# A change to a kernel

A Trainium2 kernel in raw Bass. Each change is traced through the code before it is run; then its result is given, and at the end why.

## The inputs

The reference program's inputs, by name, type and shape:

~~~text
L0_attn_x: float32 [8, 256, 128]
L0_attn_W_in: float32 [4, 128, 776]
L0_attn_conv_w: float32 [4, 512, 4]
L0_attn_conv_b: float32 [4, 512]
L0_attn_dt_bias: float32 [4, 8]
L0_attn_A_log: float32 [4, 8]
L0_attn_D: float32 [4, 8]
L0_attn_gate_norm_w: float32 [4, 256]
L0_attn_W_out: float32 [4, 256, 128]
L0_attn_block_norm_w: float32 [4, 128]
L0_attn_final_norm_w: float32 [128]
L0_ffn_router_w: float32 [128, 16]
L0_ffn_gate_w: float32 [16, 128, 64]
L0_ffn_up_w: float32 [16, 128, 64]
L0_ffn_down_w: float32 [16, 64, 128]
L0_ffn_shared_gate_w: float32 [128, 128]
L0_ffn_shared_up_w: float32 [128, 128]
L0_ffn_shared_down_w: float32 [128, 128]
L0_c: float32 [8, 128]
L0_wmod: float32 [128, 768]
L1_attn_w_qkv: float32 [128, 384]
L1_attn_b_qkv: float32 [384]
L1_attn_w_proj: float32 [128, 128]
L1_attn_b_proj: float32 [128]
L1_ffn_router_w: float32 [128, 16]
L1_ffn_wg_r: float32 [16, 128, 32]
L1_ffn_wu_r: float32 [16, 128, 32]
L1_ffn_wd_r: float32 [16, 32, 128]
L1_ffn_wg_s: float32 [2, 128, 64]
L1_ffn_wu_s: float32 [2, 128, 64]
L1_ffn_wd_s: float32 [2, 64, 128]
L1_c: float32 [8, 128]
L1_wmod: float32 [128, 768]
~~~

## The kernel

This version passes the check below. Parts that the changes do not touch are left out, as marked.

~~~python
from contextlib import ExitStack
import concourse.bass as bass
from concourse import mybir
P = 128
F32 = mybir.dt.float32
BF16 = mybir.dt.bfloat16
U32 = mybir.dt.uint32
ALU = mybir.AluOpType
ACT = mybir.ActivationFunctionType
AX = mybir.AxisListType
BATCH, SEQ, DM = 8, 256, 128
CHUNK = 128
CHUNKS = BATCH * SEQ // CHUNK
UNIT = 512
UC = UNIT // CHUNK
UNITS = BATCH * SEQ // UNIT
LAYERS = 4
# ... lines 18 to 22 left out
FREE = 1
EXPERTS, AH, AD = 16, 16, 8
PCW, PCB, PGW, PBN, PD_, PDTB, PA_, PLEN = 0, 16, 20, 22, 23, 25, 33, 41
def program(nc, x, W_in, conv_w, conv_b, dt_bias, A_log, D, gate_norm_w, W_out, block_norm_w, final_norm_w,
            c0, wmod0, c1, wmod1, router0, gate0, up0, down0, sgate0, sup0, sdown0, w_qkv, b_qkv, w_proj, b_proj,
            router1, gate1, up1, down1, sgate1, sup1, sdown1, out):
    with ExitStack() as whole:
        sb, sem = allocators(nc, whole)
        bank = [whole.enter_context(nc.psum_tensor(f"bank{i}", [P, 512], F32)) for i in range(8)]
        shared = Shared(sb, sem)
# ... lines 33 to 45 left out
def allocators(nc, ctx):
    def sb(name, shape, dt=F32):
        return ctx.enter_context(nc.sbuf_tensor(name, shape, dt))
    def sem(name):
        return ctx.enter_context(nc.semaphore(name))
    return sb, sem
class Moe:
    def __init__(self, sb, name, f, norm, mod, gate_bc):
# ... lines 54 to 58 left out
        self.gate = sb(f"{name}_gate", [P, self.groups, P])
# ... lines 60 to 62 left out
class Shared:
    def __init__(self, sb, sem):
# ... lines 65 to 79 left out
        self.s_w2 = sem("s_w2")
def mamba(nc, ctx, bank, shared, x, W_in, conv_w, conv_b, dt_bias, A_log, D, gate_norm_w, W_out, block_norm_w,
          final_norm_w, c0, wmod0, c1, wmod1, later):
    if True:
        sb, sem = allocators(nc, ctx)
# ... lines 85 to 93 left out
        wi_all = sb("wi_all", [P, LAYERS, DPROJ])
        wo_all = sb("wo_all", [P, LAYERS, 2, DM])
        par = sb("par", [P, LAYERS, PLEN])
# ... lines 97 to 110 left out
        hnT = sb("hnT", [P, UNIT])
        cv = [sb(f"cv{g}", [P, UNIT]) for g in range(4)]
        feat = [[sb(f"feat{p}_{g}", [P, UNIT]) for g in range(4)] for p in range(2)]
        sz = [sb(f"sz{p}", [P, 2, UNIT]) for p in range(2)]
# ... lines 115 to 117 left out
        ct = sb("ct", [P, 2, UC * HEADS])
        cp = sb("cp", [P, UC, P], BF16)
        edec = sb("edec", [P, UC, HEADS])
        cTs = [sb(f"cTs{p}", [P, UNIT], BF16) for p in range(2)]
        dtx = [sb(f"dtx{p}", [P, UC, DI]) for p in range(2)]
        dtxd = [sb(f"dtxd{p}", [P, 2, DI]) for p in range(2)]
        Btok = [sb(f"Btok{p}", [P, 2, NS]) for p in range(2)]
        Gs = [sb(f"Gs{p}", [P, UC, CHUNK]) for p in range(2)]
        Ssb = sb("Ssb", [P, 2, DI])
# ... lines 127 to 133 stand in the diff
        pa_w, pa_r = [sem("pa_w0"), sem("pa_w1")], [sem("pa_r0"), sem("pa_r1")]
        pd_w, pd_r = [sem("pd_w0"), sem("pd_w1")], [sem("pd_r0"), sem("pd_r1")]
        pg_w, pg_r = sem("pg_w"), sem("pg_r")
        pm_w, pm_r = sem("pm_w"), sem("pm_r")
        (s_ld, s_x, s_const, s_setup, s_par, s_mod, s_modps, s_h0, s_ms, s_rs, s_hn, s_acc, s_feat, s_v, s_e,
         s_a, s_cp, s_diff, s_edec, s_dtxd, s_y, s_M, s_yt, s_yo, s_g, s_gsq, s_ssq, s_ms2, s_rs2, s_wa, s_wb, s_hend, s_out) = (
# ... lines 140 to 147 stand in the diff
        bns = sb("bns", [P, CHUNKS, 6])
        bna = sb("bna", [P, CHUNKS, 2])
        lnt = sb("lnt", [P, CHUNKS, DM])
        gtmp = sb("gtmp", [P, 4, BATCH])
        def bcsrc(j):
            return (modt[:, 0, :], mod[0][:, 0, :], modt[:, 1, :], mod[0][:, 5, :], mod[1][:, 2, :], mod[1][:, 5, :])[j]
        NPAR = 5 * LAYERS + 2 + HEADS
        LOADS = 4 + 2 * LAYERS + NPAR
        ctx.enter_context(nc.allow_non_contiguous_dma(reason="a few small vectors, laid over partitions"))
        block = ctx.enter_context(nc.Block())
        @block.sync
        def _(sp):
            for free in (*pd_r, s_y):
                sp.sem_inc(free, FREE)
# ... lines 162 to 166 left out
            for l in range(LAYERS):
                sp.dma_start(wi_all[:, l, :], W_in[l]).then_inc(s_ld, 16)
                sp.dma_start(wo_all[:, l, :, :], W_out[l].rearrange("(q p) d -> p q d", q=2)).then_inc(s_ld, 16)
            for l in range(LAYERS):
# ... lines 171 to 185 left out
            late = [
                (m0.router[:], router0), (m1.router[:], router1),
                (m0.gate[:, 0:r0, :].rearrange("p g (e f) -> p (g e) f", f=m0.f), gate0.rearrange("e h f -> h e f")),
                (m0.up[:, 0:r0, :].rearrange("p g (e f) -> p (g e) f", f=m0.f), up0.rearrange("e h f -> h e f")),
                (m0.down[:, 0:r0, :], down0.rearrange("(g e) f d -> (e f) g d", g=r0)),
                (m0.gate[:, r0, :], sgate0), (m0.up[:, r0, :], sup0), (m0.down[:, r0, :], sdown0),
# ... lines 192 to 196 left out
                (m1.gate[:, 0:r1, :].rearrange("p g (e f) -> p (g e) f", f=m1.f), gate1.rearrange("e h f -> h e f")),
                (m1.up[:, 0:r1, :].rearrange("p g (e f) -> p (g e) f", f=m1.f), up1.rearrange("e h f -> h e f")),
                (m1.down[:, 0:r1, :], down1.rearrange("(g e) f d -> (e f) g d", g=r1)),
                (m1.gate[:, r1, :].rearrange("p (n f) -> p n f", n=2), sgate1.rearrange("n h f -> h n f")),
# ... lines 201 to 208 left out
        def _(g):
            for t, v in ((ident, 0.0), (identb, 0.0), (ones, 1.0), (triu, 1.0), (maskneg, 0.0), (selh, 0.0),
                         (selq, 0.0), (mhalf, -0.5), (cp, 0.0), (shared.moe0.sel, 0.0), (shared.moe1.sel, 0.0),
                         (shared.selm, 0.0)):
                last = nc.gpsimd.memset(t[:], v)
            last.then_inc(s_setup, 1)
# ... lines 215 to 223 left out
            for k in range(PARTS):
                nc.gpsimd.affine_select(out=selh[:], in_=selh[:], compare_op=ALU.not_equal, fill=1.0, base=-HEADS * k,
                                        pattern=[[-1, HEADS], [0, P]], channel_multiplier=1)
                last = nc.gpsimd.affine_select(out=selq[:], in_=selq[:], compare_op=ALU.not_equal, fill=1.0,
# ... lines 228 to 233 left out
                last = nc.gpsimd.affine_select(out=shared.selm[:], in_=shared.selm[:], compare_op=ALU.not_equal,
                                               fill=-1.0, base=-(AH // 4) * k, pattern=[[-1, AH // 4], [0, P]],
                                               channel_multiplier=1)
                last.then_inc(s_setup, 1)
# ... lines 238 to 243 left out
            def A(m):
                at(g, s_ms, 1, m, 1)
                nc.gpsimd.tensor_tensor(rs[:], ms[:], mhalf[:, 0:UC], ALU.pow).then_inc(s_rs, 1)
            def A2(m, p):
                g.wait_ge(pa_r[0], m * 5 + BASE + 5)
                at(g, s_edec, 1, m, 1)
                src = dtx[p][:].rearrange("p (b i) (h d) -> p b i h d", i=2, h=HEADS)[:, :, 0]
                dst = dtxd[p][:].rearrange("p b (h d) -> p b h d", h=HEADS)
                e = edec[:].rearrange("p (b i) h -> p b i h", i=2)[:, :, 0]
                for b in range(2):
                    ins = nc.gpsimd.tensor_tensor(dst[:, b], src[:, b], e[:, b, :, None].to_broadcast([P, HEADS, HD]),
# ... lines 255 to 260 stand in the diff
                at(g, s_yo, 1, n, 1)
                g.wait_ge(pa_r[0], n * 5 + 4 + BASE)
                nc.gpsimd.tensor_tensor(yt[:], yt[:], sz[p][:], ALU.mult).then_inc(s_g, 1)
# ... lines 264 to 287 stand in the diff
        @block.tensor
        def _(pe):
            pe.wait_ge(s_mod, 1)
            for i in range(2):
                for j in range(6):
                    ins = pe.matmul(PY[i][:, j * BATCH:(j + 1) * BATCH], wmod[i][:, j, :], cT[i][:],
                                    start=True, stop=True)
                ins.then_inc(s_modps, 1)
# ... lines 296 to 309 left out
                pe.wait_ge(pa_r[b], m * 5 + k // 2 + BASE)
                return PA[b], pa_w[b]
            def A1(m):
                bk, w = pa_turn(m, 0)
                at(pe, s_hn, 1, m, 1)
                for c in range(UC):
                    ins = pe.transpose(bk[:, c * P:(c + 1) * P], hn[:, c, :], ident[:])
                ins.then_inc(w, 1)
# ... lines 318 to 327 stand in the diff
                ins.then_inc(pm_w, 1)
            def proj(m, k, off):
                bk, w = pa_turn(m, k)
                pe.matmul(bk[:], wi[:, off:off + P], hnT[:], start=True, stop=True).then_inc(w, 1)
            def xproj(m, g):
                proj(m, 1 + g, XOFF + g * P)
            def zproj(m, q):
                proj(m, 5 + q, ZOFF + q * P)
# ... lines 336 to 341 stand in the diff
                at(pe, s_cp, 1, m, 1)
                at(pe, pm_r, 3, m, 2)
                dst = PM[:, 0:UNIT // 2].bitcast(BF16)
                for c in range(UC):
                    ins = pe.transpose(dst[:, c * P:(c + 1) * P], cp[:, c, :], identb[:])
                ins.then_inc(pm_w, 1)
            def A3(m, p):
                f = feat[p]
# ... lines 350 to 362 left out
                at(pe, pg_r, 4, m, 0)
# ... lines 364 to 366 left out
                ins.then_inc(pg_w, 1)
            def S(n, p):
                pe.wait_ge(pa_r[1], n * 5 + BASE + 5)
                at(pe, s_dtxd, 1, n, 1)
                at(pe, pg_r, 4, n, 1)
# ... lines 372 to 374 left out
                ins.then_inc(pg_w, 1)
            def inter(n, p):
                at(pe, pg_r, 4, n, 2)
                for b in range(2):
                    cs = slice((2 * b + 1) * P, (2 * b + 2) * P)
                    for q in range(2):
                        k = 2 * b + q
                        ins = pe.matmul(PG[:, k * P:(k + 1) * P], Ssb[:, b, q * P:(q + 1) * P], feat[p][3][:, cs],
# ... lines 383 to 390 stand in the diff
                        k = 2 * b + q
                        ins = pe.matmul(PDk[0][:, k * P:(k + 1) * P], selq[:, q, :], cTs[p][:, cs],
                                        start=True, stop=True)
                ins.then_inc(pd_w[0], 1)
# ... lines 395 to 404 stand in the diff
                    pe.matmul(bk[:, r * P:(r + 1) * P], selh[:, 4 * q + r, :], cTs[p][:, cs],
                              start=False, stop=False, skip_group_check=True)
                ins = pe.matmul(bk[:], cTs[p][:, cs], negsel[:, 4 * q:4 * q + 4, :].rearrange("k h t -> k (h t)"),
                                start=False, stop=True)
                ins.then_inc(pd_w[q], 1)
            def y(n, p, i):
                c, q = i // 2, i % 2
                at(pe, s_M, 8, n, i + 1)
                if i == 0 and not first(n):
                    at(pe, s_yt, 1, n - 1, 1)
                for r in range(4):
                    h = 4 * q + r
# ... lines 417 to 423 stand in the diff
                for c in range(UC):
                    cs = slice(c * P, (c + 1) * P)
# ... lines 426 to 434 stand in the diff
                        ins = pe.matmul(PM[:, c:c + 1], gsq[:, q, cs], ones[:, 0:1],
                                        start=(q == 0), stop=(q == 1))
                ins.then_inc(s_ssq, 1)
            pe.wait_ge(s_wa, 1)
            A1(0)
            dt(0)
            for g in range(4):
                xproj(0, g)
            cum(0)
# ... lines 444 to 484 stand in the diff
                for u in range(1, UNITS):
                    step(l, u)
# ... lines 487 to 495 stand in the diff
            for i in range(2):
                ins = nc.scalar.activation(cT[i][:], cT[i][:], ACT.Silu)
            ins.then_inc(s_mod, 1)
            nc.scalar.activation(par[:, :, PA_:PA_ + 8], par[:, :, PA_:PA_ + 8], ACT.Exp).then_inc(s_par, 1)
            for k in range(12):
                half = k % 2
                act.wait_ge(pa_w[half], k // 2 + 1)
                nc.scalar.activation(bc[k // 2][:, 4 * half:4 * half + 4, :].rearrange("p b d -> p (b d)"),
                                     PA[half][:], ACT.Identity).then_inc(pa_r[half], 1)
            def hnT_copy(m):
                act.wait_ge(pa_w[0], m * 5 + BASE + 1)
                nc.scalar.activation(hnT[:], PA[0][:], ACT.Identity).then_inc(pa_r[0], 1)
            def tap(m, g):
                b, k = (1 + g) % 2, (1 + g) // 2
                if not first(m):
                    at(act, s_feat, 4, m - 1, g + 1)
                if g == 0:
                    act.wait_ge(s_wa, layer_of[0] + 1)
                act.wait_ge(pa_w[b], m * 5 + k + BASE + 1)
                nc.scalar.activation(cv[g][:], PA[b][:], ACT.Identity, bias=pla[:, PCB + g:PCB + g + 1],
                                     scale=pla[:, PCW + 4 * g + 3:PCW + 4 * g + 4]).then_inc(s_acc, 1)
# ... lines 517 to 525 left out
            def tail(m, p):
                act.wait_ge(pa_w[1], m * 5 + 5 + BASE)
                nc.scalar.activation(Btok[p][:].rearrange("p b n -> p (b n)"), PA[1][:, 0:2 * NS],
                                     ACT.Identity).then_inc(pa_r[1], 1)
                at(act, pg_w, 4, m, 1)
                nc.scalar.activation(Gs[p][:].rearrange("p c t -> p (c t)"), PG[:], ACT.Identity).then_inc(pg_r, 1)
            def expv(m):
                at(act, s_v, 1, m, 1)
                nc.scalar.activation(va[2][:], va[1][:], ACT.Exp, scale=-1.0).then_inc(s_e, 1)
            def expd(m):
                at(act, s_dtxd, 1, m, 0)
# ... lines 537 to 556 stand in the diff
            hnT_copy(0)
            expv(0)
            for g in range(4):
                tap(0, g)
            expd(0)
            silus(0, 0)
            tail(0, 0)
# ... lines 564 to 583 stand in the diff
                    tail(n + 1, 1 - p)
            step(0, 0)
            with act.Fori(0, LAYERS - 1) as l:
                for u in range(1, UNITS):
                    step(l, u)
# ... lines 589 to 599 stand in the diff
                cS.link(V.tensor_copy(mod[i][:].rearrange("p j b -> p (j b)"), PY[i][:, 0:6 * BATCH]))
            for i in range(2):
                for j in (2, 5):
                    cS.link(V.tensor_scalar(gtmp[:, 0, :], mod[i][:, j, :], 0.0, 2.0, ALU.is_ge, ALU.mult))
                    cS.link(V.scalar_tensor_tensor(gtmp[:, 1, :], mod[i][:, j, :], -1.0, mod[i][:, j, :],
                                                   ALU.mult, ALU.max))
                    cS.link(V.tensor_scalar(gtmp[:, 1, :], gtmp[:, 1, :], 0.25, None, ALU.max))
                    cS.link(V.scalar_tensor_tensor(mod[i][:, j, :], gtmp[:, 0, :], -1.0, gtmp[:, 1, :],
                                                   ALU.add, ALU.mult))
            cS.link(V.tensor_scalar(modt[:, 0, :], mod[0][:, 1, :], 1.0, None, ALU.add))
# ... lines 610 to 612 left out
            def layer_norm(k):
                for c in range(CHUNKS):
                    ins = V.bn_stats(bns[:, c, :], x_tok[:, c, :])
                cS.link(ins)
                for c in range(CHUNKS):
                    ins = V.bn_aggr(bna[:, c, :], bns[:, c, :])
                cS.link(ins)
# ... lines 620 to 624 left out
                cS.link(ins)
# ... lines 626 to 631 left out
            cS.link(V.tensor_tensor(v4(h_tok), v4(lnt), brow(bc[0]), ALU.mult))
            cS.link(V.tensor_tensor(v4(h_tok), v4(h_tok), brow(bc[1]), ALU.add))
            def fold_a(l):
                if not first(l):
                    v.wait_ge(pa_w[0], l * UNITS * 5 - 1 + BASE)
                    at(v, s_acc, 16, l, 0)
                V.tensor_copy(pla[:], par[:, l, :]).then_inc(s_par, 1)
                v.wait_ge(s_par, 2 * l + 2)
                V.tensor_scalar(wi[:], wi_all[:, l, :], pla[:, PBN:PBN + 1], None, ALU.mult).then_inc(s_wa, 1)
            def fold_b(l):
                V.tensor_copy(plb[:], par[:, l, :]).then_inc(s_par, 1)
                v.wait_ge(s_par, 2 * l + 3)
                for q in range(2):
                    ins = V.tensor_scalar(wo[:, q, :], wo_all[:, l, q, :], plb[:, PGW + q:PGW + q + 1], None, ALU.mult)
# ... lines 646 to 659 stand in the diff
                for c in range(UC):
                    ins = V.tensor_scalar(hn[:, c, :], h_tok[:, hs + c, :], rs[:, c:c + 1], None, ALU.mult)
                ins.then_inc(s_hn, 1)
            ch = lambda t: t.rearrange("p (c h) -> p c h", h=HEADS)
            def dt_bias_add(m):
                at(v, pm_w, 3, m, 1)
                V.tensor_tensor(ch(va[0][:]), ch(PM[:, 0:UC * HEADS]),
                                pla[:, None, PDTB:PDTB + 8].to_broadcast([P, UC, HEADS]), ALU.add).then_inc(pm_r, 1)
                at(v, pm_r, 3, m, 1)
                V.scalar_tensor_tensor(va[1][:], va[0][:], -1.0, va[0][:], ALU.mult, ALU.max).then_inc(s_v, 1)
            def softplus(m):
                e, s, s2, p = va[2][:], va[4][:], va[5][:], va[6][:]
                at(v, s_e, 1, m, 1)
                cA.link(V.tensor_scalar(va[3][:], e, 2.0, None, ALU.add))
                cA.link(V.reciprocal(va[3][:], va[3][:]))
                cA.link(V.tensor_tensor(s, e, va[3][:], ALU.mult))
                cA.link(V.tensor_tensor(s2, s, s, ALU.mult))
                cA.link(V.tensor_scalar(p, s2, 1.0 / 15, None, ALU.mult))
                for k in (13, 11, 9, 7, 5, 3):
                    cA.link(V.scalar_tensor_tensor(p, p, 1.0 / k, s2, ALU.add, ALU.mult))
                cA.link(V.scalar_tensor_tensor(p, p, 1.0, s, ALU.add, ALU.mult))
                cA.link(V.tensor_scalar(va[0][:], va[0][:], 0.0, None, ALU.max))
                cA.link(V.scalar_tensor_tensor(dts[:].rearrange("p c h -> p (c h)"), p, 2.0, va[0][:],
# ... lines 683 to 686 left out
            def split(m):
                at(v, pm_w, 3, m, 2)
                cA.link(V.tensor_copy(ct[:].rearrange("p k c -> p (k c)"), PM[:, 0:2 * UC * HEADS]))
                v.sem_inc(pm_r, 1)
                r = va[3][:]
                split3(V, cA.link, [cp[:, :, k * HEADS:(k + 1) * HEADS] for k in range(PARTS)], ch(ct[:, 0, :]),
                       ch(r)).then_inc(s_cp, 1)
                V.tensor_tensor(va[7][:], ct[:, 1, :], ct[:, 0, :], ALU.subtract).then_inc(s_diff, 1)
            def cT_copy(m, p):
                at(v, pm_w, 3, m, 3)
                V.tensor_copy(cTs[p][:], PM[:, 0:UNIT // 2].bitcast(BF16)).then_inc(pm_r, 1)
            def taps(m, g):
                b, k = (1 + g) % 2, (1 + g) // 2
                at(v, s_acc, 4, m, g + 1)
                src = PA[b][:].rearrange("p (b t) -> p b t", b=2)
                acc = cv[g][:].rearrange("p (b t) -> p b t", b=2)
                for s in (1, 2, 3):
                    j = PCW + 4 * g + 3 - s
                    ins = V.scalar_tensor_tensor(acc[:, :, s:], src[:, :, :SEQ - s], pla[:, j:j + 1], acc[:, :, s:],
                                                 ALU.mult, ALU.add)
                    if s < 3:
                        cA.link(ins)
                    else:
                        ins.then_inc(pa_r[b], 1)
            def dtx_(m, p):
                for j in range(2):
                    b, k = (7 + j) % 2, (7 + j) // 2
                    v.wait_ge(pa_w[b], m * 5 + k + BASE + 1)
                    V.tensor_tensor(dtx[p][:, 2 * j:2 * j + 2, :].rearrange("p c (h d) -> p (c h) d", h=HEADS),
                                    PA[b][:].rearrange("p (c d) -> p c d", d=HD),
                                    dts[:, 2 * j:2 * j + 2, :].rearrange("p c h -> p (c h)")[:, :, None]
                                    .to_broadcast([P, 2 * HEADS, HD]), ALU.mult).then_inc(pa_r[b], 1)
                cA.end()
            def M(n, p, i):
# ... lines 721 to 740 stand in the diff
                                                 ALU.mult, ALU.add)
                ins.then_inc(s_yt, 1)
            def meansq(n):
                at(v, s_ssq, 1, n, 1)
                V.tensor_scalar(ms2[:], PM[:, 0:UC], 1.0 / DI, EPS, ALU.mult, ALU.add).then_inc(s_ms2, 1)
            def residual(n, hs, turn):
                cB.start(n)
                at(v, s_rs2, 1, n, 1)
                v.wait_ge(pg_w, turn + 1)
                for c in range(UC):
                    ins = V.scalar_tensor_tensor(h_tok[:, hs + c, :], PG[:, c * P:(c + 1) * P], rs2[:, c:c + 1],
                                                 h_tok[:, hs + c, :], ALU.mult, ALU.add)
                cB.link(ins)
                v.sem_inc(pg_r, 1)
                cB.end()
# ... lines 756 to 761 stand in the diff
                taps(0, g)
            split(0)
# ... lines 764 to 813 stand in the diff
            cS.link(V.tensor_reduce(lnv[:], lnt[:], AX.X, ALU.add))
            v.wait_ge(s_h0, 2)
            cS.link(V.tensor_scalar(lnv[:], lnv[:], 1.0 / DM, EPS, ALU.mult, ALU.add))
            v.sem_inc(s_h0, 3)
            v.wait_ge(s_h0, 6)
            for c in range(CHUNKS):
                ins = V.scalar_tensor_tensor(lnt[:, c, :], h_tok[:, c, :], lnv[:, c:c + 1], bc[2][:, c // 2, :],
                                             ALU.mult, ALU.mult)
            cS.link(ins)
            V.tensor_tensor(x_tok[:], x_tok[:], lnt[:], ALU.add).then_inc(s_out, 1)
            v.wait_ge(s_out, 1)
class Norm:
    def __init__(self, nc, sb, sem, shared, mod, j, bk, w, r, per, tag, keep=False):
# ... lines 827 to 831 left out
        self.xn, self.hT = sb(f"{tag}_xn", [P, UC, DM]), sb(f"{tag}_hT", [P, UNIT])
        self.modu = sb(f"{tag}_modu", [P, 2, BATCH if keep else 2])
        self.s_var, self.s_rstd, self.s_xn, self.s_mod = (sem(f"{tag}_{n}") for n in ("var", "rstd", "xn", "mod"))
# ... lines 835 to 837 left out
    def stats(self, v, u, link, units=1):
# ... lines 839 to 843 left out
        to = seqs if self.keep else slice(0, 2)
# ... lines 845 to 858 left out
    def gpsimd(self, g, u, units=1, turn=None):
        g.wait_ge(self.s_var, u + 1 if turn is None else turn)
# ... lines 861 to 863 left out
    def tensor(self, pe, u, turn=None):
        pe.wait_ge(self.s_xn, u + 1)
        pe.wait_ge(self.r, (u * self.per if turn is None else turn) + FREE)
# ... lines 867 to 869 left out
    def scalar(self, act, u, turn=None):
        act.wait_ge(self.s_mod, u + 1 if turn is None or first(u) else 2)
        act.wait_ge(self.w, (u * self.per if turn is None else turn) + 1)
# ... lines 873 to 882 left out
def mixture(nc, ctx, bank, shared, mo, tag):
    sb, sem0 = allocators(nc, ctx)
    sem = lambda n: sem0(f"{tag}_{n}")
    PGate, PUp, PCo, PAcc, PM = bank[0:2], bank[2:4], bank[4:6], bank[6], bank[7]
    s_mix, s_down, s_lg, s_ex, s_co, s_chain, s_end = (sem(n) for n in "s_mix s_down s_lg s_ex s_co s_chain s_end".split())
    gate_w, gate_r = [sem("gate_w0"), sem("gate_w1")], [sem("gate_r0"), sem("gate_r1")]
    up_w, up_r = [sem("up_w0"), sem("up_w1")], [sem("up_r0"), sem("up_r1")]
    co_w, co_r = [sem("co_w0"), sem("co_w1")], [sem("co_r0"), sem("co_r1")]
    acc_w, acc_r, pm_w, pm_r = sem("acc_w"), sem("acc_r"), sem("pm_w"), sem("pm_r")
# ... lines 892 to 895 left out
    norm = Norm(nc, sb, sem, shared, mo.mod, 3, PM, pm_w, pm_r, PMT, tag)
# ... lines 897 to 907 left out
    coT = sb(f"{tag}_coT", [P, UNIT], BF16)
    sg = [sb(f"{tag}_sg{i}", [P, UNIT]) for i in range(2)]
    it = [sb(f"{tag}_it{i}", [P, UNIT]) for i in range(2)]
# ... lines 911 to 913 left out
    def _(sp):
        for free in (*gate_r, *up_r, *co_r, acc_r, pm_r, s_down):
            sp.sem_inc(free, FREE)
# ... lines 917 to 921 left out
    def _(pe):
        def gate_up(u, g):
            b = g % 2
            for bk, w, r, wt_ in ((PGate[b], gate_w[b], gate_r[b], mo.gate), (PUp[b], up_w[b], up_r[b], mo.up)):
# ... lines 926 to 939 left out
        with pe.Fori(0, UNITS) as u:
            norm.tensor(pe, u)
            pe.wait_ge(pm_r, u * PMT + 1 + FREE)
# ... lines 943 to 949 left out
            pe.wait_ge(pm_r, u * PMT + 2 + FREE)
            dst = PM[:, 0:UNIT // 2].bitcast(BF16)
# ... lines 952 to 955 left out
            pe.wait_ge(pm_r, u * PMT + 3 + FREE)
# ... lines 957 to 976 left out
    def _(v):
# ... lines 978 to 980 left out
        ch = Chain(v, s_chain, LN_LINKS + 15 + (4 if mo.norm else 0) + R + 1)
        link = ch.link
        v.wait_ge(shared.s_w2, 16 * shared.late)
        with v.Fori(0, UNITS) as u:
# ... lines 985 to 988 left out
            v.sem_inc(pm_r, 1)
# ... lines 990 to 1016 left out
            V.tensor_copy(coT[:], PM[:, 0:UNIT // 2].bitcast(BF16)).then_inc(pm_r, 1)
            for g in range(G):
# ... lines 1019 to 1022 left out
                if g < R:
# ... lines 1024 to 1027 left out
                    v.sem_inc(co_r[b], 1)
                    v.sem_inc(s_mix, 1)
                else:
                    V.tensor_tensor(it[b][:], sg[b][:], PUp[b][:], ALU.mult).then_inc(up_r[b], 1)
                    v.wait_ge(up_r[b], u * turns[b] + g // 2 + 1 + FREE)
                    v.sem_inc(s_mix, 1)
            residual(v, V, link, u, shared, mo.gate_bc, res, PAcc, s_down, (u + 1) * G + FREE, acc_r, u + 1)
            ch.end()
def residual(v, V, link, u, shared, gate_bc, res, bk, s_done, value, r, r_value, bias=None):
    v.wait_ge(s_done, value)
    acc = bk[:].rearrange("p (c d) -> p c d", d=DM)
    if bias is not None:
        link(V.tensor_tensor(res[:], acc, bias[:, None, :].to_broadcast([P, UC, DM]), ALU.add))
        acc = res[:]
    for b in range(2):
        ins = V.tensor_tensor(res[:, 2 * b:2 * b + 2, :], acc[:, 2 * b:2 * b + 2, :],
                              gate_bc[:, 2 * u + b, None, :].to_broadcast([P, 2, DM]), ALU.mult)
    ins.then_inc(r, 1)
    v.wait_ge(r, r_value + FREE)
    x = shared.x_tok[:, bass.ds(u * UC, UC), :]
    link(V.tensor_tensor(x, x, res[:], ALU.add))
def attention(nc, ctx, bank, shared):
    sb, sem = allocators(nc, ctx)
    PS, PT, PO, PX, PZ = bank[0:2], bank[2:4], bank[4:6], bank[6], bank[7]
    ps_w, ps_r = [sem("ps_w0"), sem("ps_w1")], [sem("ps_r0"), sem("ps_r1")]
    pt_w, pt_r = [sem("pt_w0"), sem("pt_w1")], [sem("pt_r0"), sem("pt_r1")]
    px_w, px_r, pz_w, pz_r = sem("px_w"), sem("px_r"), sem("pz_w"), sem("pz_r")
    po_r = [sem("po_r0"), sem("po_r1")]
    s_zero, s_par, s_vn, s_vp, s_mp, s_pv, s_on, s_qs, s_ks, s_chain, s_gchain = (
        sem(f"at_{n}") for n in "zero par vn vp mp pv on qs ks chain gchain".split())
    s_st = [sem("at_st0"), sem("at_st1")]
# ... lines 1059 to 1066 left out
    norm = Norm(nc, sb, sem, shared, shared.mod[1], 0, PX, px_w, px_r, XT, "at", keep=True)
    hT = norm.hT
    wq = sb("wq", [P, 2, DM])
    qk = [sb("qT", [P, UNIT]), sb("kT", [P, UNIT])]
    parts = sb("parts", [P, 2 * PARTS, UNIT], BF16)
# ... lines 1072 to 1084 left out
    on = sb("on", [P, 2, DM])
# ... lines 1086 to 1088 left out
    def turn(eng, g, h):
# ... lines 1090 to 1092 left out
    def _(sp):
        for free in (*ps_r, *pt_r, *po_r, px_r, pz_r):
            sp.sem_inc(free, FREE)
# ... lines 1096 to 1109 left out
    def _(g):
# ... lines 1111 to 1127 left out
        ch = Chain(g, s_gchain, 2 * 4)
        ch.start(0)
        for b in range(2):
            g.wait_ge(px_r, 3 + FREE)
            ch.link(split_k(0, b, ch.link))
            g.sem_inc(s_ks, 1)
# ... lines 1134 to 1137 left out
        with g.Fori(0, UNITS - 1) as u:
            ch.start(u + 1)
            for b in range(2):
# ... lines 1141 to 1144 left out
                g.sem_inc(s_ks, 1)
# ... lines 1146 to 1150 left out
    def _(pe):
        def scores(n, g, h):
            i, bk, before = turn(pe, g, h)
# ... lines 1154 to 1169 left out
        def scores_T(n, g, h):
            i, bk, before = turn(pe, g, h)
# ... lines 1172 to 1223 left out
        def segment(n, g, nn, gg, x, before, out=None, more=True):
            for h in range(GH):
# ... lines 1226 to 1230 left out
                elif h == 2:
                    maxima(n, g, 1)
                elif h == 5:
                    weigh(n, g, 0)
                elif h == 6 and gg is not None:
                    maxima(nn, gg, 0)
                if g == 1 and more:
                    if h == 2:
                        norm.tensor(pe, n + 1, x)
                    elif h in (4, 6):
                        project(x, (h - 4) // 2)
                if g == 2 and more and h == 0:
                    project(x - 4, 2)
                if out is not None:
                    if h in (2, 4):
                        turn_o(*out, h // 2 - 1, x)
                    elif h == 6:
# ... lines 1248 to 1266 left out
        segment(u, 1, u, 2, x, (u, 0), more=False)
        segment(u, 2, u, 3, x, (u, 1), (u, 0), more=False)
        segment(u, 3, u, None, x, (u, 2), more=False)
# ... lines 1270 to 1275 left out
    def _(act):
# ... lines 1277 to 1290 left out
        def segment(n, g, x, before=None, after=None, out=None, more=True):
            for h in range(GH):
                i, bk, earlier = turn(act, g, h)
# ... lines 1294 to 1302 left out
                if g == 1 and more:
                    if h == 3:
                        norm.scalar(act, n + 1, x)
                    elif h in (5, 7):
# ... lines 1307 to 1322 left out
        segment(u, 1, x, (u, 0), x, more=False)
        segment(u, 2, x, (u, 1), None, (u, 0), more=False)
        segment(u, 3, x, (u, 2), x + 2, more=False)
# ... lines 1326 to 1328 left out
    def _(v):
# ... lines 1330 to 1333 left out
        def release_q(n, b):
            v.wait_ge(pt_w[1], (n - 1) * AH + (b + 1) * GH)
            v.sem_inc(s_qs, 1)
        def reduce(n, g, h):
            i, bk, before = turn(v, g, h)
# ... lines 1339 to 1341 left out
        def maxima(n, g, q, link):
            v.wait_ge(ps_r[1], n * AH + (g * GH + (q + 1) * QH) // 2 + FREE)
            if not (g == 0 and q == 0 and isinstance(n, int)):
# ... lines 1345 to 1349 left out
        def add_bias(x):
# ... lines 1351 to 1354 left out
            v.sem_inc(s_vn, 1)
        def normalise(n, b, c, x, link):
# ... lines 1357 to 1362 left out
            v.sem_inc(s_on, 1)
# ... lines 1364 to 1372 left out
        def segment(n, g, nn, gg, x, link, out=None, more=False):
            for h in range(GH):
# ... lines 1375 to 1380 left out
                elif h == 6 and gg is not None:
                    maxima_T(nn, gg, 0)
                if out is not None:
                    if h in (2, 4):
                        normalise(*out, h // 2 - 1, x, link)
                    elif h == 7:
                        add(*out, x, link)
                if more:
                    if g == 1 and h == 0:
                        norm.scale(v, n + 1, 2)
                    elif g == 1 and h == 7:
# ... lines 1392 to 1395 left out
                    elif g == 2 and h == 0:
                        v.wait_ge(s_vp, 2 * n + 2)
                        add_bias(x - 4)
                    elif g == 3 and h == 6:
                        v.wait_ge(s_st[1], (n + 1) * LOADS)
                        split_q(1, link)
                    elif g == 0 and h == 0:
# ... lines 1403 to 1410 left out
        ch = Chain(v, s_chain, LEAD)
# ... lines 1412 to 1418 left out
        for b in range(2):
            split_q(b, ch.link)
            v.sem_inc(s_qs, 1)
# ... lines 1422 to 1430 left out
        ch = Chain(v, s_chain, BODY, LEAD)
        with v.Fori(0, UNITS - 1) as u:
            x = u * XT + LEADX
            ch.start(u)
            segment(u, 1, u, 2, x, ch.link, more=True)
            segment(u, 2, u, 3, x + 4, ch.link, (u, 0), more=True)
            segment(u, 3, u + 1, 0, x, ch.link, more=True)
            segment(u + 1, 0, u + 1, 1, x + 8, ch.link, (u, 1), more=True)
# ... lines 1439 to 1446 left out
        add(u, 1, x + 4, ch.link)
def store(nc, ctx, shared, out):
    s_out = ctx.enter_context(nc.semaphore("s_store"))
    block = ctx.enter_context(nc.Block())
    @block.sync
    def _(sp):
        sp.dma_start(out.rearrange("b (i p) d -> p (b i) d", p=P), shared.x_tok[:]).then_inc(s_out, 16)
        sp.wait_ge(s_out, 16)
# ... lines 1455 to 1461 stand in the diff
    def start(self, n):
        self.n, self.k = n, 0
    def link(self, ins):
        self.k += 1
        ins.then_inc(self.sem, 1)
        self.eng.wait_ge(self.sem, self.n * self.per + self.base + self.k)
    def end(self):
        assert self.k == self.per, self.k
# ... lines 1470 to 1493 left out
~~~

## The check

Each version is built for the chip and then run in the instruction-level simulator with its race detector on. The run must end, and the outputs must be finite and agree with the reference within bounds. A version can fail by a data race, a semaphore race, a deadlock, NaN or inf, wrong values, a read of memory that it has not written, or a refusal by the build. The simulator fills memory that was never written with NaN and refuses most reads of bytes that still belong to an earlier tile.

## Change 1, to the kernel above

~~~diff
--- before.py
+++ after.py
@@ -127,7 +127,7 @@
         Ei = sb("Ei", [P, 2, 2, CHUNK])
         yi = sb("yi", [P, 2, 2, CHUNK])
         eb = [sb(f"eb{i}", [P, 4, CHUNK]) for i in range(2)]
-        yt = sb("yt", [P, 2, UNIT])
+        yts = [sb(f"yt{p}", [P, 2, UNIT]) for p in range(2)]
         gsq = sb("gsq", [P, 2, UNIT])
         ms2 = sb("ms2", [P, UC])
         rs2 = sb("rs2", [P, UC])
@@ -140,8 +140,11 @@
             sem(n) for n in ("s_ld s_x s_const s_setup s_par s_mod s_modps s_h0 s_ms s_rs s_hn s_acc s_feat s_v "
                              "s_e s_a s_cp s_diff s_edec s_dtxd s_y s_M s_yt s_yo s_g s_gsq s_ssq s_ms2 s_rs2 s_wa s_wb s_hend "
                              "s_out").split())
-        dchA, dchB, dchS = sem("dchA"), sem("dchB"), sem("dchS")
+        dchA, dchB, dchP, dchS = sem("dchA"), sem("dchB"), sem("dchP"), sem("dchS")
         BASE = 6
+        def pd_turn(i):
+            c, q = i // 2, i % 2
+            return c if q == 1 or c == 0 else c + 1
         def at(eng, s, per, n, m):
             eng.wait_ge(s, n * per + m)
         lnv = sb("lnv", [P, CHUNKS])
@@ -255,6 +258,7 @@
                                                   ALU.mult)
                 ins.then_inc(s_dtxd, 1)
             def gate(n, p):
+                yt = yts[p]
                 at(g, s_yt, 1, n, 1)
                 odd = yt[:].rearrange("p q (b i t) -> p q b i t", b=2, i=2)[:, :, :, 1, :]
                 nc.gpsimd.tensor_tensor(odd, odd, yi[:].rearrange("p b q t -> p q b t"), ALU.add).then_inc(s_yo, 1)
@@ -264,24 +268,23 @@
             def C(n):
                 at(g, s_ms2, 1, n, 1)
                 nc.gpsimd.tensor_tensor(rs2[:], ms2[:], mhalf[:, 0:UC], ALU.pow).then_inc(s_rs2, 1)
-            def step(n, p, more=True):
-                if not first(n):
-                    gate(n - 1, 1 - p)
-                if more:
-                    A(n + 1)
+            def step(n, p, more=True, more2=True):
                 if not first(n):
                     C(n - 1)
+                gate(n, p)
+                if more2:
+                    A(n + 2)
                 if more:
                     A2(n + 1, 1 - p)
             A(0)
+            A(1)
             A2(0, 0)
             step(0, 0)
             with g.Fori(0, LAYERS - 1) as l:
                 for u in range(1, UNITS + 1):
                     step(l * UNITS + u, u % 2)
             for u in range(1, UNITS):
-                step((LAYERS - 1) * UNITS + u, u % 2, u < UNITS - 1)
-            gate(LAYERS * UNITS - 1, 1)
+                step((LAYERS - 1) * UNITS + u, u % 2, u < UNITS - 1, u < UNITS - 2)
             C(LAYERS * UNITS - 1)
             g.wait_ge(s_h0, 5)
             nc.gpsimd.tensor_tensor(lnv[:], lnv[:], mhalf[:], ALU.pow).then_inc(s_h0, 1)
@@ -318,10 +321,6 @@
             def dt(m):
                 pe.wait_ge(pa_r[0], m * 5 + BASE + 1)
                 at(pe, pm_r, 3, m, 0)
-                if isinstance(m, int) and m < 3:
-                    pass
-                else:
-                    at(pe, s_ms2, 1, m - 3, 1)
                 for c in range(UC):
                     ins = pe.matmul(PM[:, c * HEADS:(c + 1) * HEADS], hnT[:, c * P:(c + 1) * P],
                                     wi[:, DTOFF:DPROJ], start=True, stop=True)
@@ -336,6 +335,8 @@
             def cum(m):
                 at(pe, s_a, 1, m, 1)
                 at(pe, pm_r, 3, m, 1)
+                if not (isinstance(m, int) and m < 2):
+                    at(pe, s_ms2, 1, m - 2, 1)
                 pe.matmul(PM[:, 0:UC * HEADS], triu[:], av[:], start=True, stop=True)
                 pe.matmul(PM[:, UC * HEADS:2 * UC * HEADS], ones[:], av[:], start=True, stop=True).then_inc(pm_w, 1)
             def cTr(m):
@@ -383,8 +384,7 @@
                                         start=True, stop=True)
                 ins.then_inc(pg_w, 1)
             def Einter(n, p):
-                at(pe, pm_r, 3, n, 3)
-                at(pe, pd_r[0], 5, n, 0 + FREE)
+                at(pe, pd_r[0], 5, n, 1 + FREE)
                 for b in range(2):
                     cs = slice((2 * b + 1) * P, (2 * b + 2) * P)
                     for q in range(2):
@@ -395,10 +395,9 @@
             def decay(n, p, i):
                 c, q = i // 2, i % 2
                 cs = slice(c * P, (c + 1) * P)
-                if q == 0:
-                    at(pe, pd_r[0], 5, n, 1 + c + FREE)
-                else:
-                    at(pe, pd_r[1], 4, n, c + FREE)
+                if i == 0:
+                    at(pe, pm_r, 3, n, 3)
+                at(pe, pd_r[q], 5 - q, n, pd_turn(i) + FREE)
                 bk = PDk[q]
                 pe.matmul(bk[:], identb[:], maskneg[:].rearrange("p h t -> p (h t)"), start=True, stop=False)
                 for r in range(4):
@@ -417,7 +416,8 @@
                     ins = pe.matmul(PY[q][32 * r:32 * r + 32, c * P:(c + 1) * P],
                                     dtx[p][:, c, h * HD:(h + 1) * HD], eb[q][:, r, :], start=True, stop=True)
                 ins.then_inc(s_y, 1)
-            def outp(n, l, turn):
+            def outp(n, p, l, turn):
+                yt = yts[p]
                 at(pe, s_g, 1, n, 1)
                 pe.wait_ge(pg_r, turn)
                 at(pe, s_wb, 1, l, 1)
@@ -426,9 +426,9 @@
                     for q in range(2):
                         ins = pe.matmul(PG[:, cs], yt[:, q, cs], wo[:, q, :], start=(q == 0), stop=(q == 1))
                 ins.then_inc(pg_w, 1)
-            def sumsq(n, m):
+            def sumsq(n, turn):
                 at(pe, s_gsq, 1, n, 1)
-                at(pe, pm_r, 3, m, 3)
+                pe.wait_ge(pm_r, turn)
                 for c in range(UC):
                     cs = slice(c * P, (c + 1) * P)
                     for q in range(2):
@@ -444,41 +444,46 @@
             cTr(0)
             zproj(0, 0)
             zproj(0, 1)
+            decay(0, 0, 0)
+            decay(0, 0, 1)
             A3(0, 0)
             def step(l, u, more=True):
                 n, p = l * UNITS + u, u % 2
-                Einter(n, p)
                 for i in range(8):
-                    decay(n, p, i)
                     if i == 0:
                         S(n, p)
+                        Einter(n, p)
+                        if more:
+                            A1(n + 1)
                     elif i == 1:
                         inter(n, p)
-                    if more:
-                        if i == 1:
-                            A1(n + 1)
-                        elif i == 2:
+                        if more:
                             if u == UNITS - 1:
                                 pe.wait_ge(s_wa, l + 2)
                             dt(n + 1)
-                        elif i in (3, 4, 5, 6):
-                            xproj(n + 1, i - 3)
+                    elif i == 2:
+                        if first(n):
+                            pe.wait_ge(pg_r, 3)
+                            pe.sem_inc(pg_w, 1)
+                        else:
+                            outp(n - 1, 1 - p, l if u > 0 else l - 1, n * 4 + 3)
+                    elif i == 3 and not first(n):
+                        sumsq(n - 1, (n + 1) * 3 + 1 if more else n * 3 + 3)
+                    if more:
+                        if i in (2, 3, 4, 5):
+                            xproj(n + 1, i - 2)
                         if i == 5:
                             cum(n + 1)
                         elif i == 7:
                             cTr(n + 1)
-                    if i >= 1:
-                        y(n, p, i - 1)
-                y(n, p, 7)
+                    y(n, p, i)
+                    if i < 6:
+                        decay(n, p, i + 2)
                 if more:
                     zproj(n + 1, 0)
                     zproj(n + 1, 1)
-                if first(n):
-                    pe.sem_inc(pg_w, 1)
-                else:
-                    outp(n - 1, l if u > 0 else l - 1, n * 4 + 3)
-                    sumsq(n - 1, n + 1 if more else n)
-                if more:
+                    decay(n + 1, 1 - p, 0)
+                    decay(n + 1, 1 - p, 1)
                     A3(n + 1, 1 - p)
             step(0, 0)
             with pe.Fori(0, LAYERS - 1) as l:
@@ -487,9 +492,9 @@
                 step(l + 1, 0)
             for u in range(1, UNITS):
                 step(LAYERS - 1, u, u < UNITS - 1)
-            outp(LAYERS * UNITS - 1, LAYERS - 1, LAYERS * UNITS * 4)
+            outp(LAYERS * UNITS - 1, 1, LAYERS - 1, LAYERS * UNITS * 4)
             pe.wait_ge(s_ms2, LAYERS * UNITS - 1)
-            sumsq(LAYERS * UNITS - 1, LAYERS * UNITS - 1)
+            sumsq(LAYERS * UNITS - 1, LAYERS * UNITS * 3)
         @block.scalar
         def _(act):
             act.wait_ge(s_ld, 16 * LOADS)
@@ -537,20 +542,18 @@
                 at(act, s_diff, 1, m, 1)
                 nc.scalar.activation(edec[:].rearrange("p c h -> p (c h)"), va[7][:], ACT.Exp).then_inc(s_edec, 1)
             def Eint(n):
-                at(act, pd_w[0], 5, n, 1)
+                at(act, pd_w[0], 5, n, 2)
                 nc.scalar.activation(Ei[:].rearrange("p b q t -> p (b q t)"), PDk[0][:], ACT.Exp).then_inc(pd_r[0], 1)
             def Scopy(n):
                 at(act, pg_w, 4, n, 2)
                 nc.scalar.activation(Ssb[:].rearrange("p b d -> p (b d)"), PG[:], ACT.Identity).then_inc(pg_r, 1)
             def E(n, i):
                 c, q = i // 2, i % 2
-                if q == 0:
-                    at(act, pd_w[0], 5, n, 2 + c)
-                else:
-                    at(act, pd_w[1], 4, n, 1 + c)
+                at(act, pd_w[q], 5 - q, n, pd_turn(i) + 1)
                 at(act, s_y, 8, n, max(i - 1, 0) + FREE)
                 nc.scalar.activation(eb[q][:].rearrange("p h t -> p (h t)"), PDk[q][:], ACT.Exp).then_inc(pd_r[q], 1)
-            def square(n):
+            def square(n, p):
+                yt = yts[p]
                 at(act, s_g, 1, n, 1)
                 nc.scalar.activation(gsq[:], yt[:], ACT.Square).then_inc(s_gsq, 1)
             layer_of = [0]
@@ -564,20 +567,20 @@
             def step(l, u, more=True):
                 n, p = l * UNITS + u, u % 2
                 layer_of[0] = l + 1 if u == UNITS - 1 else l
-                Eint(n)
                 for i in range(8):
                     E(n, i)
                     if i == 0:
                         Scopy(n)
-                    elif i == 3 and not first(n):
-                        square(n - 1)
+                        Eint(n)
+                        if more:
+                            hnT_copy(n + 1)
+                    elif i == 1 and not first(n):
+                        square(n - 1, 1 - p)
                     if more:
-                        if i == 1:
-                            hnT_copy(n + 1)
-                        elif i == 2:
+                        if i == 2:
                             expv(n + 1)
-                        elif i >= 4:
-                            tap(n + 1, i - 4)
+                        if i in (3, 4, 5, 6):
+                            tap(n + 1, i - 3)
                 if more:
                     expd(n + 1)
                     silus(n + 1, 1 - p)
@@ -589,11 +592,11 @@
                 step(l + 1, 0)
             for u in range(1, UNITS):
                 step(LAYERS - 1, u, u < UNITS - 1)
-            square(LAYERS * UNITS - 1)
+            square(LAYERS * UNITS - 1, 1)
         @block.vector
         def _(v):
             V = nc.vector
-            cA, cB, cS = Chain(v, dchA, KA), Chain(v, dchB, KB), Chain(v, dchS, 0)
+            cA, cB, cP, cS = Chain(v, dchA, KA), Chain(v, dchB, KB), Chain(v, dchP, KP), Chain(v, dchS, 0)
             cS.start(0)
             for i in range(2):
                 v.wait_ge(s_modps, i + 1)
@@ -646,14 +649,15 @@
                 ins.then_inc(s_wb, 1)
                 v.wait_ge(s_wb, l + 1)
             def A1a(m, hs):
-                cA.start(m)
+                cP.start(m)
                 for c in range(UC):
                     ins = V.tensor_tensor_reduce(out=sq[:, c, :], in0=h_tok[:, hs + c, :], in1=h_tok[:, hs + c, :],
                                                  scale=1.0, scalar=0.0, op0=ALU.mult, op1=ALU.add,
                                                  accum_out=ss[:, c:c + 1])
-                cA.link(ins)
+                cP.link(ins)
                 V.tensor_scalar(ms[:], ss[:], 1.0 / DM, EPS, ALU.mult, ALU.add).then_inc(s_ms, 1)
             def A1b(m, hs):
+                cA.start(m)
                 if not first(m):
                     v.wait_ge(pa_w[0], m * 5 - 4 + BASE)
                 at(v, s_rs, 1, m, 1)
@@ -721,20 +725,18 @@
                 c, q = i // 2, i % 2
                 if i == 0:
                     at(v, pg_r, 4, n, 1)
-                if q == 0:
-                    at(v, pd_r[0], 5, n, 2 + c + FREE)
-                else:
-                    at(v, pd_r[1], 4, n, 1 + c + FREE)
+                at(v, pd_r[q], 5 - q, n, pd_turn(i) + 1 + FREE)
                 V.tensor_tensor(eb[q][:], eb[q][:], Gs[p][:, c, None, :].to_broadcast([P, 4, CHUNK]),
                                 ALU.mult).then_inc(s_M, 1)
             def yinter(n):
                 if not first(n):
                     at(v, s_yo, 1, n - 1, 1)
                 at(v, pg_w, 4, n, 3)
-                at(v, pd_r[0], 5, n, 1 + FREE)
+                at(v, pd_r[0], 5, n, 2 + FREE)
                 V.tensor_tensor(yi[:].rearrange("p b q t -> p (b q t)"), PG[:], Ei[:].rearrange("p b q t -> p (b q t)"),
                                 ALU.mult).then_inc(pg_r, 1)
             def gate(n, p):
+                yt = yts[p]
                 for q in range(2):
                     at(v, s_y, 8, n, 7 + q + FREE)
                     ins = V.scalar_tensor_tensor(yt[:, q, :], feat[p][q][:], plb[:, PD_ + q:PD_ + q + 1], PY[q][:],
@@ -756,6 +758,7 @@
             fold_a(0)
             A1a(0, 0)
             A1b(0, 0)
+            A1a(1, UC)
             dt_bias_add(0)
             softplus(0)
             for g in range(4):
@@ -764,50 +767,51 @@
             cT_copy(0, 0)
             dtx_(0, 0)
             fold_b(0)
-            def step(l, u, more=True):
+            def step(l, u, more=True, more2=True):
                 n, p = l * UNITS + u, u % 2
-                if not first(n):
-                    gate(n - 1, 1 - p)
-                if more:
-                    if u == UNITS - 1:
-                        fold_a(l + 1)
-                    A1a(n + 1, (u + 1) % UNITS * UC)
+                if more and u == UNITS - 1:
+                    fold_a(l + 1)
                 for i in range(8):
                     M(n, p, i)
-                    if i == 2:
+                    if i == 1:
                         yinter(n)
+                    elif i == 4:
+                        if first(n):
+                            v.sem_inc(pg_r, 1)
+                        else:
+                            meansq(n - 1)
+                    elif i == 6 and not first(n):
+                        residual(n - 1, (u - 1) % UNITS * UC, n * 4 + 3)
+                        if u == 0:
+                            fold_b(l)
                     if more:
                         if i == 0:
                             A1b(n + 1, (u + 1) % UNITS * UC)
-                        elif i == 2:
+                        elif i == 1:
                             dt_bias_add(n + 1)
                         elif i == 3:
                             softplus(n + 1)
-                        elif i >= 4:
-                            taps(n + 1, i - 4)
-                        if i == 6:
+                            taps(n + 1, 0)
+                        elif i in (4, 5):
+                            taps(n + 1, i - 3)
+                        elif i == 6:
                             split(n + 1)
+                            taps(n + 1, 3)
                 if more:
                     cT_copy(n + 1, 1 - p)
-                if first(n):
-                    v.sem_inc(pg_r, 1)
-                else:
-                    meansq(n - 1)
+                gate(n, p)
+                if more2:
+                    A1a(n + 2, (u + 2) % UNITS * UC)
                 if more:
                     dtx_(n + 1, 1 - p)
-                if not first(n):
-                    residual(n - 1, (u - 1) % UNITS * UC, n * 4 + 3)
-                if u == 0 and not first(n):
-                    fold_b(l)
             step(0, 0)
             with v.Fori(0, LAYERS - 1) as l:
                 for u in range(1, UNITS):
                     step(l, u)
                 step(l + 1, 0)
             for u in range(1, UNITS):
-                step(LAYERS - 1, u, u < UNITS - 1)
+                step(LAYERS - 1, u, u < UNITS - 1, u < UNITS - 2)
             last = LAYERS * UNITS - 1
-            gate(last, 1)
             meansq(last)
             residual(last, (UNITS - 1) * UC, (last + 1) * 4)
             cS.link(V.tensor_tensor(lnt[:], h_tok[:], h_tok[:], ALU.mult))
@@ -1455,7 +1459,7 @@
 LN_LINKS = 2
 def first(m):
     return isinstance(m, int) and m == 0
-KA, KB = 1 + 14 + 4 + 8, 1
+KA, KB, KP = 14 + 4 + 8, 1, 1
 class Chain:
     def __init__(self, eng, sem, per, base=0):
         self.eng, self.sem, self.per, self.base = eng, sem, per, base
~~~

### Trace

1. Hunks in order.
- `yt` becomes `yts[p]`: one more [P, 2, 512] F32, 4 KiB a partition.
- `dchP` and `pd_turn` are new.
- gpsimd: `gate(n)` moves into its own step, `A` runs two units ahead, `C(n-1)` comes first.
- PE: `dt` loses its `s_ms2` wait and `cum` gains one. `Einter` takes turn 1 of PDk[0]. `decay` runs two tiles ahead, and the first two of unit n+1 precede `A3(n+1)`. `outp` moves to i=2 and `sumsq` to i=3.
- ACT: `Eint` follows `E(n,0)`, `square` moves to i=1, taps to i=3..6.
- Vector: `A1a` gets chain cP, `gate(n)` moves to the step end, `yinter` to i=1, `meansq` to i=4, `residual` and `fold_b` to i=6. KA drops by 1 and KP=1.

2. Space. Growth is 4 KiB beside declarations partly left out, so the total cannot be formed. No printed line shows an overflow.

3. PDk turns. `pd_turn` gives i=0,2,4,6 → 0,2,3,4 and i=1,3,5,7 → 0,1,2,3. `Einter` holds turn 1, so bank 0 has five turns and bank 1 four, matching `5 - q`. With FREE=1, n=0: `decay(0,0,0)` waits pd_r[0]≥1 and `E` waits pd_w[0]≥1. `Einter` then waits ≥2, `Eint` waits pd_w≥2, `yinter` waits pd_r≥3 and `decay(0,0,2)` waits ≥3. At n=1, decay 0 waits ≥6, which is five reads plus FREE. The counts agree.

4. Is `cTs` ready for `Einter`, which lost its pm_r wait? `decay` with i=0 waits `pm_r` ≥ 3n+3, and `Einter(n)` follows it on PE. Closed by that wait.

5. PG. Turns are A3, S, inter, outp. Unit 0: PE waits pg_r≥3 and raises pg_w to 4; Vector raises pg_r at i=4. That sequencer increment could be early only if `yinter(0)` were still running, but `dt_bias_add(1)` and the softplus links behind it wait on later completions of the FIFO Vector engine. For n≥1 `outp(n-1)` waits pg_r≥4n+3 (`yinter(n)`), and `residual` waits pg_w≥4n+4 and releases to 4n+4 for `A3(n+1)`. At the end, outp(15) waits 64 and residual waits 65.

6. PM, where a wait was removed. In step n PE runs dt(n+1), `sumsq(n-1, 3(n+1)+1)`, then cum(n+1). `sumsq` waits for `dt_bias_add(n+1)`, the reader of dt. `cum(m)` waits s_ms2≥m-1=n, which is `meansq(n-1)`. For m=2 that is 1, meansq(0); for m<2 no sumsq has run. So dt(n+2) also follows the last meansq. At n=15 there is no dt, and turn 48 means that all of unit 15 has been read. The final sumsq waits 48 and s_ms2≥15. No overwrite and no bank clash.

7. Does `square(n-1)` overwrite `gsq` while `sumsq(n-2)` reads it? `E(n,1)` precedes it on ACT and waits pd_w[1] from decay(n,1), issued on PE after sumsq(n-2); the Trainium skill states that matmuls complete in program order. square(15) follows s_g=16, which needs y(15,7), after sumsq(14). Closed.

8. `yts[p]`. `gate(n)` writes after s_y of unit n; readers of unit n-2 are outp(n-2) and square(n-2), both in step n-1 and before y(n,·) through PE and ACT order. PY: y(n+1,0) waits s_yt≥n+1 from gate(n). `sz` and `feat` of parity 1-p: ACT passes square(n-1), which waits s_g≥n, before silus(n+1). Unit 0 has no earlier reader. `yi`: yinter(n) waits s_yo≥n. `Ei`: Einter(n+1) follows the pg_r≥4n+3 wait, at n=0 the explicit `wait_ge(pg_r, 3)`.

9. Running ahead. `A1a(n+2)` reads h_tok of unit n+2, last written by residual(n-2) in step n-1. At u=2 and 3 the offset `(u + 2) % UNITS` gives 0 and 1, as it should. `ms`: A1b(n+1) has waited s_rs for the prior read. `rs`: A(n+2) waits s_ms≥n+3, raised on Vector after A1b(n+1). Prologue: A1a(1) follows A1b(0). Counts: A covers 0,1 and n+2 up to n=13, so 16 on both engines. cP waits m+1. cA has 14 in softplus, 4 in split, 8 in taps: 26=KA.

10. Layer folds. `fold_a(l+1)` at u=3 waits for pa_w[0] past zproj(n) and s_acc of 16(l+1); dtx_(n) before it already implies the silus. `fold_b(l)` at u=0, i=6 follows residual(n-1), hence outp(n-1) with the old `wo`. plb was used by gate(n-1) a step earlier, and gate(n) comes later in this step. s_par alternates 2,3,4,5 as its waits ask.

11. Deadlock? For a middle unit, PE at i=0 needs E0, A1b(n+1) (Vector after M0) and M0. At i=1 inter needs Scopy; dt needs hnT_copy, which ACT reaches after Eint. Vector yinter needs inter, issued before y1. PE i=2 needs yinter and gate(n-1). i=3 needs square (ACT i=1) and dt_bias_add (Vector i=1). xproj 2 at i=4 needs taps 0 at Vector i=3, which needs E3 from decay 3, issued at PE i=1.

12. xproj 3 at i=5 needs taps 1 (Vector i=4, after meansq), while meansq there needs sumsq, already issued at PE i=3. cum needs softplus and meansq. M6 needs decay 6 from PE i=4; split needs cum; cTr at i=7 needs split, which precedes M7. Then y7 and cT_copy free gate(n), A1a and dtx_; A3's last turn follows dtx_. gpsimd C(n-1) needs meansq, and residual follows it. No arrow points back.

13. Tail. Step 15 runs without `more`; gpsimd runs gate(15) in its step and then C(15). Vector's meansq(15) and residual(15) match the final PE outp and sumsq.

14. The riskiest new access is sumsq into PM between dt and cum; `at(pe, s_ms2, 1, m - 2, 1)` and the pm_r turn close it. No fault was found. What remains is the unseen space total and unprinted lines, so the forecast is a pass.

Verdict before the run: it passes the check (chance of passing: 83 in 100).

### Result

The version passed the check.

## Why change 1 passed

A near version failed with a semaphore race:

~~~text
SemaphoreRace: PE (I-552) increments semaphore 109:pg_w from 3 to 4 and is not ordered after DVE (I-3226)'s wait for it >= 3, which can be met by PE (I-533) (incremented it to 3) and also by this update: on hardware the wait may pass after either.
~~~

From that version to this one:

~~~diff
--- before.py
+++ after.py
@@ -464,4 +464,5 @@
                     elif i == 2:
                         if first(n):
+                            pe.wait_ge(pg_r, 3)
                             pe.sem_inc(pg_w, 1)
                         else:
~~~

In unit 0 the place most easily broken is the stand-in turn on `pg_w`. `A3`, `S` and `inter` raise it to 1, 2 and 3, and `pe.sem_inc(pg_w, 1)` makes 4 where no earlier unit has an `outp`. `yinter(0)` waits for 3.

The kernel before the change raised it after `y(n, p, 7)`. That `y` needs `M(0,7)`, which Vector issues after `yinter(0)`, so the wait had passed. The change moves it to i=2, where PE has only met `y(0,1)`, hence `M(0,1)`, and Vector issues that before `yinter(0)`.

The near version lacks `pe.wait_ge(pg_r, 3)`. Its message names the 3 to 4 increment and a DVE wait for >= 3, which are `sem_inc` and `yinter(0)`: in the printed code no other Vector wait on `pg_w` is for 3. The added line waits for `yinter(0)` to complete, since its `then_inc(pg_r, 1)` makes 3.

The rule comes from the message: an increment that could also meet a wait must be ordered after it, or after the increments that the wait counts. The Trainium skill's PSUM page adds that a sequencer increment can fire while a matmul is in flight, so `PG` could be read before `inter` finishes; this was not run on a chip.

Vector's own `v.sem_inc(pg_r, 1)` follows `M(0,4)`, hence `decay(0,0,4)`, issued after PE's wait.

The trace in hindsight. Step 5 came nearest: it puts "PE waits pg_r≥3" before the rise of `pg_w` to 4. It gives no reason why that order matters, and step 8 credits the line only with protecting `Ei`; the semaphore race it prevents is never stated.

Step 5's "could be early only if `yinter(0)` were still running" is enough. Vector's increment of `pg_r` from 3 to 4 must follow PE's wait for 3 or the increments that this wait counts, of which `yinter(0)` makes the last. The chain `M(0,4)`, `E(0,4)`, `decay(0,0,4)` orders it after the wait as well.

The pass settles step 2's open space total, and in the simulator the unprinted lines of step 14.

To carry over. When a bare `sem_inc` standing in for a skipped turn moves earlier, check that its engine has already waited for something that follows every wait the increment could also satisfy, or the increments that such a wait counts.
